# A change to a kernel

A Trainium2 kernel in raw Bass. Each change is traced through the code before it is run; then its result is given, and at the end why.

## The inputs

From the reference program:

~~~python
kernel_name = 'mk_dlrm_tower_d1_rec_r8_1bdcd7'
~~~

The reference program's inputs, by name, type and shape:

~~~text
dense_ctx: float32 [1024, 16]
ids: int32 [1024, 39]
tbl_0: float32 [1250, 16]
tbl_1: float32 [1250, 16]
tbl_2: float32 [12500, 16]
tbl_3: float32 [1000, 16]
tbl_4: float32 [12500, 16]
tbl_5: float32 [1000, 16]
tbl_6: float32 [1000, 16]
tbl_7: float32 [1250, 16]
tbl_8: float32 [1000, 16]
tbl_9: float32 [12500, 16]
tbl_10: float32 [1250, 16]
tbl_11: float32 [1250, 16]
tbl_12: float32 [1000, 16]
tbl_13: float32 [12500, 16]
tbl_14: float32 [1000, 16]
tbl_15: float32 [1000, 16]
tbl_16: float32 [12500, 16]
tbl_17: float32 [1250, 16]
tbl_18: float32 [1000, 16]
tbl_19: float32 [1250, 16]
tbl_20: float32 [12500, 16]
tbl_21: float32 [125000, 16]
tbl_22: float32 [1000, 16]
tbl_23: float32 [12500, 16]
tbl_24: float32 [12500, 16]
tbl_25: float32 [1250, 16]
tbl_26: float32 [12500, 16]
tbl_27: float32 [1250, 16]
tbl_28: float32 [12500, 16]
tbl_29: float32 [125000, 16]
tbl_30: float32 [125000, 16]
tbl_31: float32 [12500, 16]
tbl_32: float32 [125000, 16]
tbl_33: float32 [125000, 16]
tbl_34: float32 [1250, 16]
tbl_35: float32 [12500, 16]
tbl_36: float32 [125000, 16]
tbl_37: float32 [125000, 16]
tbl_38: float32 [12500, 16]
W_top1: float32 [272, 512]
b_top1: float32 [512]
W_top2: float32 [512, 256]
b_top2: float32 [256]
W_top3: float32 [256, 1]
L0_rec_w0: float32 [39, 39, 128]
L0_rec_w1: float32 [39, 64, 128]
L0_rec_w2: float32 [39, 64, 128]
L0_rec_b0: float32 [128]
L0_rec_b1: float32 [128]
L0_rec_b2: float32 [128]
~~~

## The kernel

This version passes the check below. Parts that the changes do not touch are left out, as marked.

~~~python
import concourse.bass as bass
from concourse import mybir
from contextlib import ExitStack
BATCH, FIELDS, DIM = 1024, 39, 16
LAYER = 128
NEXT = LAYER // 2
BLOCK = 64
BLOCKS = BATCH // BLOCK
COLS = BLOCK * DIM
BANK = 512
PAIRS = (FIELDS + 1) // 2
SHIFTS = FIELDS // 2 + 1
PER = 3
T0 = -(-SHIFTS // PER)
T1 = -(-FIELDS * NEXT // 128)
ROWS0 = PER * FIELDS
LAST0 = (SHIFTS - PER * (T0 - 1)) * FIELDS
REPEATS = 5
SROWS = REPEATS * FIELDS
STEP = 2 * T1 + T0
REST = T1 - T0
SHIFT = [11 * t % FIELDS for t in range(T1)]
TWIN = T1 - 1
assert sorted((SHIFT[t] + 25 * half) % FIELDS for t in range(T1) for half in range(2)) == sorted([0] + [*range(FIELDS)])
TOP1, TOP2 = 512, 256
TILES1, TILES2 = TOP1 // 128, TOP2 // 128
HALVES = BATCH // BANK
HI_AT, HI2_AT, LO_AT, COPY_AT = 0, 32, 64, 96
DENSE_ROWS = LO_AT + DIM
KINDS = ["GFFGFFF", "GFDGF" * 2 + "GFHGF" + "GFDGF", "GFFGF" + "GFFGD" + "GFHGF" + "GFDGF"]
SHORT = 12
TILES = [list(range(T0)),
         list(range(T0)) + list(range(T0, T0 + 5)) + [TWIN] + list(range(T0 + 5, TWIN)),
         list(range(T0, T1)) + list(range(T0))]
assert all(ts[SHORT] == TWIN for ts in TILES[1:])
assert all(k.count("H") == 1 and k[SHORT] == "H" for k in KINDS[1:])
END_KINDS = KINDS
FIRST_KINDS = "DFFDFFF"
SPLITS = [[t for t, ks in enumerate(zip(*both)) if set(ks) & set("GD")] + [t for t, ks in enumerate(zip(*both)) if "H" in ks]
          for both in zip(KINDS, END_KINDS)]
FULLS = [[t for t, ks in enumerate(zip(*both)) if "F" in ks] for both in zip(KINDS, END_KINDS)]
SPLIT_AT = [0, len(SPLITS[0]), len(SPLITS[0]) + len(SPLITS[1])]
FULL_AT = [0, len(FULLS[0]), len(FULLS[0]) + len(FULLS[1])]
N_SPLIT = sum(map(len, SPLITS))
N_FULL = sum(map(len, FULLS))
PRODS, PARTS = 6, 4
CHUNKS = [(0, 7), (7, 13), (13, PAIRS - 2)]
ALONE = PAIRS - 2
ORDER = [(1, t) for t in range(T1)] + [(0, t) for t in range(T0)] + [(2, t) for t in range(T1)]
L1, L0, L2 = 0, T1, T1 + T0
AT = [L0, L1, L2]
PROLOGUE = -1
LAST = BLOCKS - 1
def rows(l, t):
    if l == 0:
        return ROWS0 if t < T0 - 1 else LAST0
    return 128
def field_at(l, t, p):
    shift = SHIFT[TILES[l][t]]
    if l and TILES[l][t] == TWIN:
        p = p % NEXT
    return (p + shift) % FIELDS
def tile_slot(parity, tile):
    return parity * T0 + tile if tile < T0 else T0 + tile
def is_step(n, m):
    return isinstance(n, int) and n == m
def in_end(n):
    return isinstance(n, int) and n >= LAST - 1
def order(n):
    tiles = list(ORDER)
    for step, first in ((PROLOGUE, L0), (0, L1)):
        if is_step(n, step):
            tiles[first:first + 2] = [tiles[first + 1], tiles[first]]
    return tiles
def kinds_of(n):
    table = END_KINDS if in_end(n) else KINDS
    if is_step(n, PROLOGUE):
        table = [FIRST_KINDS] + KINDS[1:]
    return [table[l][t] for l, t in order(n)]
def before(n):
    return n - 1 if isinstance(n, int) and n > 0 else None
def kind(n, j):
    return kinds_of(n)[j] if j >= 0 else kinds_of(before(n))[STEP + j]
def executed(n):
    js = range(L0, L2) if is_step(n, PROLOGUE) else range(STEP)
    return [j for j in js if not (is_step(n, LAST) and L0 <= j < L2)]
def begun(n, kinds):
    prologue = sum(k in kinds for k in FIRST_KINDS)
    of_step = sum(k in kinds for ks in KINDS for k in ks)
    if in_end(n):
        return prologue + (LAST - 1) * of_step + (n - LAST + 1) * sum(k in kinds for ks in END_KINDS for k in ks)
    return n * of_step + prologue
def reached(n, j, kinds):
    if is_step(n, PROLOGUE):
        return sum(kind(n, i) in kinds for i in range(L0, j + 1))
    if j < 0:
        return begun(n, kinds) - sum(kind(n, i) in kinds for i in range(j + 1, 0))
    return begun(n, kinds) + sum(kind(n, i) in kinds for i in executed(n) if i <= j)
def earlier(n, j):
    return [i for i in reversed(executed(n)) if i < j] + list(range(-1, -STEP - 1, -1))
def product_slot(j):
    return j % PRODS
def product_before(n, j):
    return next(i for i in earlier(n, j) if product_slot(i % STEP) == product_slot(j))
def part_slot(n, j):
    if j < 0:
        return part_slot(before(n), STEP + j)
    return sum(k != "F" for k in kinds_of(n)[:j]) % PARTS
def parts_before(n, j):
    return next(i for i in earlier(n, j) if kind(n, i) != "F" and part_slot(n, i) == part_slot(n, j))
def first_held(n, l):
    return next(j for j in range(AT[l], AT[l] + T1) if kind(n, j) in "DH")
def build(nc, ids, base, table, w0, w0t, w1, w2, b0, b1, b2, dense, wt1, bt1, wt2, bt2, wt3, out):
    f32, f32r, i32 = mybir.dt.float32, mybir.dt.float32r, mybir.dt.int32
    ALU = mybir.AluOpType
    ACT = mybir.ActivationFunctionType
    AX = mybir.AxisListType
    x0_rows = nc.dram_tensor("x0_rows", [BLOCKS, SROWS, COLS], f32, kind="Internal").ap()
    with ExitStack() as ctx:
        def sb(name, shape, dt=f32):
            return ctx.enter_context(nc.sbuf_tensor(name, shape, dt))
        def ps(name):
            return ctx.enter_context(nc.psum_tensor(name, [128, COLS], f32))
        def sem(name):
            return ctx.enter_context(nc.semaphore(name))
# ... lines 126 to 129 left out
        emb = [sb(f"emb{p}", [128, PAIRS * DIM]) for p in range(2)]
        stack_at = nc.sbuf_base
        x0_stack = sb("x0_stack", [128, COLS])
        SLOTS = 2 * T0 + REST
# ... lines 134 to 151 left out
        STAGED = -(-(N_SPLIT + len(FULLS[0]) + T0) * LAYER // COLS)
# ... lines 153 to 155 left out
        w0t_stage = stage[:, N_SPLIT + len(FULLS[0]):N_SPLIT + len(FULLS[0]) + T0, :]
# ... lines 157 to 173 left out
        first_written = sem("first_written")
# ... lines 175 to 177 left out
        rows_gathered = [sem(f"rows_gathered{p}") for p in range(2)]
        rows_written = sem("rows_written")
        rows_repeated = sem("rows_repeated")
        stack_loaded = sem("stack_loaded")
        stack_copied = sem("stack_copied")
        tile_loaded = [sem(f"tile_loaded{q}") for q in range(SLOTS)]
        w0_loaded = sem("w0_loaded")
        w0_cleared = sem("w0_cleared")
# ... lines 186 to 216 left out
        block = ctx.enter_context(nc.Block())
        def each_step(eng, step):
            step(0, 0)
            step(1, 1)
            with eng.Fori(1, BLOCKS // 2 - 2) as g:
                step(2 * g, 0)
                step(2 * g + 1, 1)
            for n in range(BLOCKS - 4, BLOCKS):
                step(n, n % 2)
        def top_bank(layer, c, m):
            bank = lambda z, i: z[:, i * BANK:(i + 1) * BANK]
            free, busy = accumulator(0, LAST % 2), accumulator(1, LAST % 2)
            if layer == 3:
                return bank(busy, c)
            places = ((free, xk[0]), (busy, xk[1])) if layer == 1 else ((free,), (xk[0],))
            return bank(places[c][m // 2], m % 2)
        def past_end(n, ahead):
            return isinstance(n, int) and n + ahead > LAST
        def gathered(m, parity):
            return 8 * PAIRS * (m + 2 - parity) - (1 - parity) * 16 * (PAIRS - 1)
        FIRST_WRITES = 16 * (REPEATS * len(CHUNKS) + 2)
        def accumulator(l, parity):
            return acc[1 - parity if l == 0 else parity]
        def held(n, parity, j):
            l = order(n)[j][0]
            if kind(n, j) not in "DH" or l == 0 or l == 2 and past_end(n, 1):
                return prod[:, product_slot(j), :]
            return xk[1] if l == 1 else accumulator(0, parity)
        @block.sync
        def _(sp):
            def load_weights():
                n = len(SPLITS[0])
                sp.dma_start(w_stage[0:ROWS0, 0:n, :], w0[:, 0:n, :]).then_inc(w0_loaded, 16)
                sp.dma_start(w0f_stage[0:ROWS0, 0:len(FULLS[0]) - 1, :], w0[:, n:T0 - 1, :]).then_inc(w0_loaded, 16)
                sp.dma_start(w0f_stage[0:LAST0, len(FULLS[0]) - 1, :], w0[0:LAST0, T0 - 1, :]).then_inc(w0_loaded, 16)
                sp.dma_start(w0t_stage[0:ROWS0, 1:T0 - 1, :], w0t[:, 1:T0 - 1, :]).then_inc(w0_loaded, 16)
                sp.dma_start(w0t_stage[0:LAST0, T0 - 1, :], w0t[0:LAST0, T0 - 1, :]).then_inc(w0_loaded, 16)
                sp.wait_ge(w0_cleared, 1)
                sp.dma_start(w0t_stage[FIELDS:ROWS0, 0, :], w0t[FIELDS:ROWS0, 0, :]).then_inc(w0_loaded, 16)
                for l, b in enumerate((b0, b1, b2)):
                    sp.dma_start(bias[:, l:l + 1], b).then_inc(bias_loaded, 16)
                for l, w in ((1, w1), (2, w2)):
                    n, f = len(SPLITS[l]), len(FULLS[l])
                    sp.dma_start(w_stage[:, SPLIT_AT[l]:SPLIT_AT[l] + n, :],
                                 w[0:n * 128, :].rearrange("(t p) s -> p t s", p=128)).then_inc(w12_loaded, 16)
                    sp.dma_start(wfull[:, FULL_AT[l]:FULL_AT[l] + f, :],
                                 w[n * 128:, :].rearrange("(t p) s -> p t s", p=128)
                                 ).then_inc(w12_loaded, 16)
            def load_top():
                sp.dma_start(wt1_sb[0:NEXT, 0, :], wt1[NEXT:2 * NEXT, :]).then_inc(top_loaded, 16)
                sp.dma_start(wt1_sb[NEXT:128, 0, :], wt1[0:NEXT, :]).then_inc(top_loaded, 16)
                sp.dma_start(wt1_sb[:, 1, :], wt1[128:256, :]).then_inc(top_loaded, 16)
                sp.dma_start(wt2_sb, wt2.rearrange("(t p) n -> p t n", p=128)).then_inc(top_loaded, 16)
                sp.dma_start(wt3_sb[:, :], wt3).then_inc(top_loaded, 16)
# ... lines 271 to 273 left out
                for at in (HI_AT, HI2_AT, COPY_AT):
                    sp.dma_start(dense_sb[at:at + DIM, 0:BATCH], dense).then_inc(top_loaded, 16)
                for at in (HI_AT, HI2_AT, LO_AT):
                    sp.dma_start(wt1d_sb[at:at + DIM, :], wt1[256:256 + DIM, :]).then_inc(top_loaded, 16)
            def rows_ap(m, row, dims):
                return bass.AP(x0_rows.tensor, (m * SROWS + row) * COLS, dims)
            def write_rows(m, parity):
                sp.wait_ge(rows_gathered[parity], gathered(m, parity))
                sp.nop(nofuse=True)
                sp.dma_start(rows_ap(m, 0, [[DIM, 128], [2 * COLS, PAIRS - 1], [1, DIM]]),
                             emb[parity][:, 0:(PAIRS - 1) * DIM].rearrange("p (i d) -> p i d", d=DIM)
                             ).then_inc(rows_written, 16)
                sp.dma_start(rows_ap(m, FIELDS - 1, [[DIM, BLOCK], [1, DIM]]),
                             emb[parity][0:BLOCK, (PAIRS - 1) * DIM:PAIRS * DIM]).then_inc(rows_written, 16)
            def repeat_rows(m):
                sp.wait_ge(rows_written, 2 * 16 * m)
                sp.nop(nofuse=True)
                sp.dma_start(rows_ap(m, FIELDS, [[COLS, FIELDS], [FIELDS * COLS, REPEATS - 1], [1, COLS]]),
                             rows_ap(m, 0, [[COLS, FIELDS], [0, REPEATS - 1], [1, COLS]])
                             ).then_inc(rows_repeated, 16)
            def load_stack(m):
                sp.wait_ge(rows_repeated, 16 * m)
                sp.nop(nofuse=True)
                for g in range(PER):
                    sp.dma_start(x0_stack[g * FIELDS:(g + 1) * FIELDS, :], rows_ap(m, g, [[COLS, FIELDS], [1, COLS]])
                                 ).then_inc(stack_loaded, 16)
            def load_tile(m, parity, tile):
                slot = tile_slot(parity, tile)
                if tile == TWIN:
                    for half in range(2):
                        sp.dma_start(x0_tiles[half * NEXT:(half + 1) * NEXT, slot, :],
                                     rows_ap(m, SHIFT[tile], [[COLS, NEXT], [1, COLS]])
                                     ).then_inc(tile_loaded[slot], 16)
                else:
                    sp.dma_start(x0_tiles[:, slot, :], rows_ap(m, SHIFT[tile], [[COLS, 128], [1, COLS]])
                                 ).then_inc(tile_loaded[slot], 16)
            def write_first():
                for (start, stop), here in zip(CHUNKS, first_gathered):
                    sp.wait_ge(here, 16 * (stop - start + (start == 0)))
                    for r in range(REPEATS):
                        sp.dma_start(rows_ap(0, r * FIELDS + 2 * start, [[DIM, 128], [2 * COLS, stop - start], [1, DIM]]),
                                     emb[0][:, start * DIM:stop * DIM].rearrange("p (i d) -> p i d", d=DIM)
                                     ).then_inc(first_written, 16)
                    if start == 0:
                        sp.dma_start(rows_ap(0, FIELDS - 1, [[DIM, BLOCK], [FIELDS * COLS, REPEATS], [1, DIM]]),
                                     emb[0][0:BLOCK, (PAIRS - 1) * DIM:PAIRS * DIM].unsqueeze(1).to_broadcast([BLOCK, REPEATS, DIM])
                                     ).then_inc(first_written, 16)
                sp.wait_ge(rows_gathered[0], gathered(0, 0))
                sp.dma_start(rows_ap(0, 2 * ALONE, [[DIM, 128], [FIELDS * COLS, REPEATS], [1, DIM]]),
                             emb[0][:, ALONE * DIM:(ALONE + 1) * DIM].unsqueeze(1).to_broadcast([128, REPEATS, DIM])
                             ).then_inc(first_written, 16)
            sp.dma_start(block_idx[0][:, :], ids[:, 0:PAIRS]).then_inc(first_ids_loaded, 16)
            sp.dma_start(rows_idx[:, :], ids).then_inc(ids_loaded, 16)
            sp.dma_start(base_sb[:, :], base).then_inc(ids_loaded, 16)
            load_weights()
            write_first()
            sp.wait_ge(first_written, FIRST_WRITES)
            for tile in (1, 0, *range(2, T1)):
                if tile_slot(0, tile) == SLOTS - STAGED:
                    sp.wait_ge(wlo_ready, 3)
                load_tile(0, 0, tile)
            write_rows(1, 1)
            repeat_rows(1)
            sp.wait_ge(product_ready, T0)
            load_stack(1)
            for tile in range(T0):
                load_tile(1, 1, tile)
            WRITE_AFTER = 9
            def step(n, parity):
                if not past_end(n, 1):
                    for t in range(REST):
                        sp.wait_ge(product_ready, reached(n, L2 + t, "FDGH"))
                        sp.nop(nofuse=True)
                        load_tile(n + 1, 1 - parity, TILES[2][t])
                        if t == WRITE_AFTER and not past_end(n, 2):
                            write_rows(n + 2, parity)
                if not past_end(n, 2):
                    repeat_rows(n + 2)
                    load_stack(n + 2)
                    for t in range(REST, T1):
                        sp.wait_ge(product_ready, reached(n, L2 + t, "FDGH"))
                        sp.nop(nofuse=True)
                        load_tile(n + 2, parity, TILES[2][t])
                elif not past_end(n, 1):
                    sp.wait_ge(product_ready, reached(n, STEP - 1, "FDGH"))
                    load_top()
            each_step(sp, step)
            sp.wait_ge(y_ready, 2)
            sp.dma_start(out.rearrange("b o -> o b"), y_sb).then_inc(y_stored, 16)
            sp.wait_ge(y_stored, 16)
        @block.gpsimd
        def _(pool):
            def take_indices(m, parity, reuse=True):
                if reuse:
                    pool.wait_ge(rows_gathered[parity], gathered(m - 2, parity))
                pool.nop(nofuse=True)
                nc.gpsimd.tensor_copy(block_idx[parity][:, :], rows_idx[:, bass.ds(m * PAIRS, PAIRS)]
                                      ).then_inc(idx_ready, 1)
                pool.wait_ge(idx_ready, m + 1)
                if is_step(m, 2):
                    pool.wait_ge(first_written, FIRST_WRITES)
                elif reuse:
                    pool.wait_ge(rows_written, 2 * 16 * (m - 2))
                pool.nop(nofuse=True)
            def gather(parity, start, stop, done=None):
                for i in range(start, stop):
                    pool.indirect_dma_start(
                        out=emb[parity][:, i * DIM:(i + 1) * DIM], out_offset=None, in_=table,
                        in_offset=bass.IndirectOffsetOnAxis(ap=block_idx[parity][:, i:i + 1], axis=0),
                    ).then_inc(done or rows_gathered[parity], 16)
            def subtract(n, j):
                r = rows(*order(n)[j])
                pool.wait_ge(hi_ready, reached(n, j, "DGH"))
                nc.gpsimd.tensor_tensor(lo[0:r, product_slot(j), :], prod[0:r, product_slot(j), :],
                                        hi[0:r, part_slot(n, j), :].bitcast(f32), ALU.subtract).then_inc(lo_ready_g, 1)
            pool.wait_ge(first_ids_loaded, 32)
            nc.gpsimd.tensor_tensor(block_idx[0][:, :], block_idx[0][:, :], first_base[:, :], ALU.add
                                    ).then_inc(idx_ready, 1)
            pool.wait_ge(idx_ready, 1)
            gather(0, PAIRS - 1, PAIRS, first_gathered[0])
            for (start, stop), here in zip(CHUNKS, first_gathered):
                gather(0, start, stop, here)
            gather(0, ALONE, ALONE + 1)
            pool.wait_ge(ids_loaded, 32)
            nc.gpsimd.tensor_tensor(rows_idx[:, :], rows_idx[:, :], base_sb[:, :], ALU.add).then_inc(idx_added, 1)
            pool.wait_ge(idx_added, 1)
            take_indices(1, 1, reuse=False)
            gather(1, 0, PAIRS)
            def layer(n, l, m=None, parity=0, gathers=(0, 0)):
                tiles = [j for j in range(AT[l], AT[l] + len(KINDS[l])) if kind(n, j) == "G"]
                start, stop = gathers
                between = max(1, len(tiles) - (4 if l == 2 else 0))
                for i, j in enumerate(tiles):
                    subtract(n, j)
                    if m is not None and i < between:
                        gather(parity, start + i * (stop - start) // between,
                               start + (i + 1) * (stop - start) // between)
            GATHERS = {1: (0, 8), 0: (8, 12), 2: (12, PAIRS)}
            take_indices(2, 0)
            layer(0, 1, 2, 0, GATHERS[1])
            def step(n, parity):
                m = None if past_end(n, 2) else n + 2
                if not past_end(n, 1):
                    layer(n, 0, m, parity, GATHERS[0])
                layer(n, 2, m, parity, GATHERS[2])
                if not past_end(n, 1):
                    m = None if past_end(n, 3) else n + 3
                    if m is not None:
                        take_indices(m, 1 - parity)
                    layer(n + 1, 1, m, 1 - parity, GATHERS[1])
            with pool.Fori(0, (BLOCKS - 3) // 2) as g:
                step(2 * g, 0)
                step(2 * g + 1, 1)
            for n in range((BLOCKS - 3) // 2 * 2, BLOCKS):
                step(n, n % 2)
        @block.scalar
        def _(act):
            def copy_stack(n):
                act.wait_ge(stack_loaded, PER * 16 * (n + 2))
                if not is_step(n, PROLOGUE):
                    act.wait_ge(product_ready, reached(n, L0 - 1, "FDGH"))
                nc.scalar.activation(xk[0][0:ROWS0, :], x0_stack[0:ROWS0, :], ACT.Copy).then_inc(stack_copied, 1)
            def relu(dst, src, l, first, last):
                return nc.scalar.activation(dst, src, ACT.Relu, bias=bias[first:last, l:l + 1])
            def evacuate(l, m, z, done, reuse=True):
                act.wait_ge(tile_used, done)
                if l == 0:
                    relu(xk[0][0:NEXT, :], z[0:NEXT, :], 0, 0, NEXT)
                    relu(xk[0][NEXT:128, :], z[0:NEXT, :], 0, 0, NEXT).then_inc(xk_ready[0], 1)
                    if reuse:
                        act.wait_ge(direct01_summed, m)
                    last = relu(direct01[NEXT:128, :], z[NEXT:128, :], 0, NEXT, 128)
                elif l == 1:
                    relu(xk[1][0:NEXT, :], z[NEXT:128, :], 1, NEXT, 128)
                    relu(xk[1][NEXT:128, :], z[NEXT:128, :], 1, NEXT, 128).then_inc(xk_ready[1], 1)
                    return
                else:
                    act.wait_ge(direct2_summed, m + 1)
                    last = relu(direct2[:, :], z[:, :], 2, 0, 128)
                last.then_inc(z_evacuated[l], 1)
            def evacuate_direct1(z):
                relu(direct01[0:NEXT, :], z[0:NEXT, :], 1, 0, NEXT).then_inc(z_evacuated[1], 1)
            def round_hi(n, parity, start, stop):
                for j in range(start, stop):
                    if kind(n, j) != "F":
                        r = rows(*order(n)[j])
                        act.wait_ge(product_ready, reached(n, j, "FDGH"))
                        if not is_step(n, PROLOGUE) or sum(k != "F" for k in kinds_of(n)[L0:j]) >= PARTS:
                            act.wait_ge(tile_used, reached(n, parts_before(n, j), "FDGH"))
                        nc.scalar.activation(hi[0:r, part_slot(n, j), :], held(n, parity, j)[0:r, :],
                                             ACT.Copy).then_inc(hi_ready, 1)
            def round_wt1():
                act.wait_ge(top_loaded, 13 * 16)
                nc.scalar.activation(wt1_hi, wt1_sb, ACT.Copy).then_inc(top_rounded, 1)
            def round_wt2():
                nc.scalar.activation(wt2_hi, wt2_sb, ACT.Copy).then_inc(top_rounded, 1)
            def copy_dense():
                nc.scalar.activation(dense_hi[COPY_AT:COPY_AT + DIM, 0:BATCH], dense_sb[COPY_AT:COPY_AT + DIM, 0:BATCH],
                                     ACT.Copy).then_inc(dense_rounded, 1)
            def round_dense():
                nc.scalar.activation(dense_r[0:LO_AT, 0:BATCH], dense_sb[0:LO_AT, 0:BATCH], ACT.Copy)
                nc.scalar.activation(wt1d_r[0:DENSE_ROWS, :], wt1d_sb[0:DENSE_ROWS, :], ACT.Copy
                                     ).then_inc(dense_rounded, 1)
            def round_logits(c):
                if c == 0:
                    act.wait_ge(top_split, 1)
                samples = slice(BLOCK + c * BANK, BLOCK + (c + 1) * BANK)
                act.wait_ge(direct01_summed, (c + 1) * BANK // BLOCK)
                nc.scalar.activation(logits_r[c][:, 0, 0:BANK], logit01[:, samples], ACT.Copy
                                     ).then_inc(logits_rounded, 1)
                act.wait_ge(direct2_summed, (c + 1) * BANK // BLOCK + 1)
                nc.scalar.activation(logits_r[c][:, 1, 0:BANK], logit2[:, samples], ACT.Copy
                                     ).then_inc(logits_rounded, 1)
            def relu_top1(c, start, stop):
                for m in range(start, stop):
                    act.wait_ge(top1_done, c * TILES1 + m + 1)
                    z = top_bank(1, c, m)
                    nc.scalar.activation(top1[c][:, m, :], z, ACT.Relu, bias=bt1_sb[:, m:m + 1])
                    nc.scalar.activation(top1_hi[c][:, m, :], z, ACT.Relu, bias=bt1_sb[:, m:m + 1]
                                         ).then_inc(top1_rounded, 1)
            def relu_top2(c):
                for m in range(TILES2):
                    act.wait_ge(top2_done, c * TILES2 + m + 1)
                    nc.scalar.activation(top2[:, m, c * BANK:(c + 1) * BANK], top_bank(2, c, m), ACT.Relu,
                                         bias=bt2_sb[:, m:m + 1]).then_inc(top2_ready, 1)
            def copy_y(c):
                act.wait_ge(y_done, c + 1)
                nc.scalar.activation(y_sb[:, c * BANK:(c + 1) * BANK], top_bank(3, c, 0)[0:1, :], ACT.Copy
                                     ).then_inc(y_ready, 1)
            act.dma_start(first_base[:, :], base[:, 0:PAIRS]).then_inc(first_ids_loaded, 16)
            act.sem_inc(z_evacuated[2], 1)
            for l in range(3):
                act.wait_ge((w0_summed, w12_loaded, w12_loaded)[l], (1, 64, 64)[l])
                n, r = len(SPLITS[l]), rows(l, 0)
                nc.scalar.activation(whi[0:r, SPLIT_AT[l]:SPLIT_AT[l] + n, :],
                                     w_stage[0:r, SPLIT_AT[l]:SPLIT_AT[l] + n, :], ACT.Copy).then_inc(whi_ready, 1)
            act.wait_ge(bias_loaded, 48)
            act.wait_ge(first_written, FIRST_WRITES)
            for g in range(PER):
                act.dma_start(x0_stack[g * FIELDS:(g + 1) * FIELDS, :],
                              bass.AP(x0_rows.tensor, g * COLS, [[COLS, FIELDS], [1, COLS]])).then_inc(stack_loaded, 16)
            copy_stack(PROLOGUE)
            round_hi(PROLOGUE, 1, L0, L2)
            evacuate(0, 0, accumulator(0, 1), T0, reuse=False)
            XK1_AFTER, DIRECT1_AFTER = 3, 4
            Z0_AFTER, Z2_AFTER = 5, 4
            TOP_AFTER, TOP1_AFTER = (9, 13), (9, 14)
            round_hi(0, 0, L1, L1 + Z2_AFTER)
            def step(n, parity):
                z1, z0, z2 = (accumulator(l, parity) for l in (1, 0, 2))
                if past_end(n, 1):
                    round_hi(n, parity, L1 + Z2_AFTER, L1 + TOP_AFTER[0])
                    round_wt1()
                    round_hi(n, parity, L1 + TOP_AFTER[0], L1 + TOP_AFTER[1])
                    copy_dense()
                    round_hi(n, parity, L1 + TOP_AFTER[1], L0)
                    round_dense()
                    round_logits(0)
                    evacuate(1, n, z1, reached(n, L0 - 1, "FDGH"))
                    evacuate_direct1(z1)
                    round_hi(n, parity, L2, L2 + TOP1_AFTER[0])
                    relu_top1(0, 0, 1)
                    round_hi(n, parity, L2 + TOP1_AFTER[0], L2 + TOP1_AFTER[1])
                    relu_top1(0, 1, 2)
                    round_hi(n, parity, L2 + TOP1_AFTER[1], STEP)
                    round_wt2()
                    relu_top1(0, 2, TILES1)
                    evacuate(2, n, z2, reached(n, STEP - 1, "FDGH"))
                    return
                round_hi(n, parity, L1 + Z2_AFTER, L0)
                copy_stack(n)
                round_hi(n, parity, L0, L0 + XK1_AFTER)
                evacuate(1, n, z1, reached(n, L0 - 1, "FDGH"))
                round_hi(n, parity, L0 + XK1_AFTER, L0 + DIRECT1_AFTER)
                evacuate_direct1(z1)
                round_hi(n, parity, L0 + DIRECT1_AFTER, L2 + Z0_AFTER)
                evacuate(0, n + 1, z0, reached(n, L2 - 1, "FDGH"))
                round_hi(n, parity, L2 + Z0_AFTER, STEP)
                round_hi(n + 1, 1 - parity, L1, L1 + Z2_AFTER)
                evacuate(2, n, z2, reached(n, STEP - 1, "FDGH"))
            each_step(act, step)
            round_logits(1)
            relu_top2(0)
            relu_top1(1, 0, TILES1)
            copy_y(0)
            relu_top2(1)
            copy_y(1)
        @block.vector
        def _(dve):
            nc.vector.memset(w0t_stage[:, 0, :], 0.0).then_inc(w0_cleared, 1)
            nc.vector.memset(direct2[:, :], 0.0).then_inc(direct2_cleared, 1)
            dve.wait_ge(direct2_cleared, 1)
            dve.wait_ge(w0_loaded, 6 * 16)
            n, f = len(SPLITS[0]), len(FULLS[0])
            nc.vector.tensor_tensor(wfull[0:ROWS0, 0:f - 1, :], w0f_stage[0:ROWS0, 0:f - 1, :],
                                    w0t_stage[0:ROWS0, n:T0 - 1, :], ALU.add)
            nc.vector.tensor_tensor(wfull[0:LAST0, f - 1, :], w0f_stage[0:LAST0, f - 1, :],
                                    w0t_stage[0:LAST0, T0 - 1, :], ALU.add)
            nc.vector.tensor_tensor(w_stage[0:ROWS0, 0:n, :], w_stage[0:ROWS0, 0:n, :],
                                    w0t_stage[0:ROWS0, 0:n, :], ALU.add).then_inc(w0_summed, 1)
            dve.wait_ge(w0_summed, 1)
            def split_weights(l):
                dve.wait_ge(whi_ready, l + 1)
                part = slice(SPLIT_AT[l], SPLIT_AT[l] + len(SPLITS[l]) - (l > 0))
                r = rows(l, 0)
                if l:
                    half = SPLIT_AT[l] + SPLITS[l].index(SHORT)
                    nc.vector.tensor_tensor(wlo[0:NEXT, half, :], w_stage[0:NEXT, half, :],
                                            whi[0:NEXT, half, :].bitcast(f32), ALU.subtract)
                    nc.vector.memset(wlo[NEXT:128, half, :].bitcast(f32), 0.0)
                nc.vector.tensor_tensor(wlo[0:r, part, :], w_stage[0:r, part, :], whi[0:r, part, :].bitcast(f32),
                                        ALU.subtract).then_inc(wlo_ready, 1)
            split_weights(0)
            def product(n, parity, j):
                l, t = order(n)[j]
                r = rows(l, t)
                if not is_step(n, PROLOGUE) or j - L0 >= PRODS:
                    dve.wait_ge(tile_used, reached(n, product_before(n, j), "FDGH"))
                tile = x0_tiles[0:r, tile_slot(1 - parity if l == 0 else parity, TILES[l][t]), :]
                in0, in1 = tile, xk[max(l - 1, 0)][0:r, :]
                nc.vector.tensor_tensor(held(n, parity, j)[0:r, :], in0, in1, ALU.mult).then_inc(product_ready, 1)
            def subtract(n, parity, j):
                r = rows(*order(n)[j])
                dve.wait_ge(hi_ready, reached(n, j, "DGH"))
                if kind(n, j) == "H":
                    half = hi[NEXT:128, part_slot(n, j), :]
                    nc.vector.tensor_tensor(half, held(n, parity, j)[NEXT:128, :], half.bitcast(f32),
                                            ALU.subtract).then_inc(lo_ready_d, 1)
                    return
                nc.vector.tensor_tensor(lo[0:r, product_slot(j), :], held(n, parity, j)[0:r, :],
                                        hi[0:r, part_slot(n, j), :].bitcast(f32), ALU.subtract).then_inc(lo_ready_d, 1)
            def tiles(n, parity, start, stop):
                delay = 1 if is_step(n, PROLOGUE) else 2
                for j in range(start, stop):
                    l, t = order(n)[j]
                    if l == 0:
                        if j == L0:
                            if not is_step(n, PROLOGUE):
                                sum_direct2(n)
                            dve.wait_ge(stack_copied, n + 2)
                        dve.wait_ge(tile_loaded[tile_slot(1 - parity, TILES[0][t])], 8 * (n + parity) + 16)
                    if j in (L1, L2):
                        dve.wait_ge(xk_ready[l - 1], n + 1)
                    if l == 1 and TILES[1][t] >= T0:
                        dve.wait_ge(tile_loaded[tile_slot(parity, TILES[1][t])],
                                    (32 if TILES[1][t] == TWIN else 16) * (n + 1))
                    if l == 1 and j == first_held(n, 1):
                        dve.wait_ge(product_ready, reached(n, -1, "FDGH"))
                    elif kind(n, j) in "DH" and not (l == 2 and j == first_held(n, 2)):
                        dve.wait_ge(lo_ready_d, reached(n, j, "DH") - 1)
                    if l == 2 and j == first_held(n, 2) and not past_end(n, 1):
                        dve.wait_ge(z_evacuated[0], n + 2)
                    product(n, parity, j)
                    if j - delay >= start and kind(n, j - delay) in "DH":
                        subtract(n, parity, j - delay)
                    if j == L1 + T1 // 2 and past_end(n, 1):
                        sum_direct2(n)
                    if j == L2 + 3:
                        dve.wait_ge(z_evacuated[1], n + 1)
                        sum_direct01(n)
                for j in range(stop - delay, stop):
                    if kind(n, j) in "DH":
                        subtract(n, parity, j)
            def clear_top(n):
                dve.wait_ge(product_ready, reached(n, -1, "FDGH"))
                nc.vector.memset(dense_sb[0:LO_AT, :], 0.0).then_inc(top_cleared, 1)
                nc.vector.memset(wt1d_sb[0:LO_AT, :], 0.0).then_inc(top_cleared, 1)
            def split_wt1():
                dve.wait_ge(top_rounded, 1)
                nc.vector.tensor_tensor(wt1_lo, wt1_sb, wt1_hi.bitcast(f32), ALU.subtract).then_inc(top_split, 1)
            def split_wt2():
                dve.wait_ge(top_rounded, 2)
                nc.vector.tensor_tensor(wt2_lo, wt2_sb, wt2_hi.bitcast(f32), ALU.subtract).then_inc(top_split, 1)
            def split_logits(c):
                samples = slice(BLOCK + c * BANK, BLOCK + (c + 1) * BANK)
                for i, logit in enumerate((logit01, logit2)):
                    dve.wait_ge(logits_rounded, 2 * c + i + 1)
                    nc.vector.tensor_tensor(logits_r[c][:, i, BANK:], logit[:, samples],
                                            logits_r[c][:, i, 0:BANK].bitcast(f32), ALU.subtract
                                            ).then_inc(logits_split[c], 1)
            def split_top1(c):
                for m in range(TILES1):
                    dve.wait_ge(top1_rounded, c * TILES1 + m + 1)
                    nc.vector.tensor_tensor(top1_lo[c][:, m, :], top1[c][:, m, :], top1_hi[c][:, m, :].bitcast(f32),
                                            ALU.subtract).then_inc(top1_split[c], 1)
            def split_dense():
                dve.wait_ge(dense_rounded, 2)
                lo_rows, copy = slice(LO_AT, LO_AT + DIM), slice(COPY_AT, COPY_AT + DIM)
                w_rows = slice(HI2_AT, HI2_AT + DIM)
                nc.vector.tensor_tensor(dense_r[lo_rows, 0:BATCH], dense_sb[copy, 0:BATCH],
                                        dense_hi[copy, 0:BATCH].bitcast(f32), ALU.subtract).then_inc(dense_split, 1)
                nc.vector.tensor_tensor(wt1d_r[w_rows, :], wt1d_sb[w_rows, :], wt1d_r[w_rows, :].bitcast(f32),
                                        ALU.subtract).then_inc(dense_split, 1)
            def sum_over_d(dst, src, column):
                return nc.vector.tensor_reduce(dst[:, bass.ds(column, BLOCK)],
                                               src[:, :].rearrange("p (s d) -> p s d", d=DIM), AX.X, ALU.add)
            def sum_direct01(m):
                sum_over_d(logit01, direct01, BLOCK * m + BLOCK).then_inc(direct01_summed, 1)
            def sum_direct2(n):
                dve.wait_ge(z_evacuated[2], n + 1)
                sum_over_d(logit2, direct2, BLOCK * n).then_inc(direct2_summed, 1)
            tiles(PROLOGUE, 1, L0, L2)
            split_weights(1)
            split_weights(2)
            def step(n, parity):
                if past_end(n, 1):
                    clear_top(n)
                    tiles(n, parity, L1, L0)
                    split_wt1()
                    split_dense()
                    split_logits(0)
                    tiles(n, parity, L2, STEP)
                    split_wt2()
                    split_top1(0)
                else:
                    tiles(n, parity, L1, STEP)
# ... lines 690 to 694 left out
        def _(pe):
            def contract(n, start, stop, z):
                columns = [slice(c * BANK, (c + 1) * BANK) for c in range(COLS // BANK)]
                def multiply(j, weights, part, first, last):
                    r = rows(*order(n)[j])
                    for c in columns:
                        for i, w in enumerate(weights):
                            mm = nc.tensor.matmul(z[:, c], w[0:r], part[0:r, c], start=first and i == 0,
                                                  stop=last and i == len(weights) - 1)
                    return mm
                def lo_part(j, tiles):
                    l, t = order(n)[j]
                    w = SPLIT_AT[l] + SPLITS[l].index(t)
                    part = hi[:, part_slot(n, j), :] if kind(n, j) == "H" else lo[:, product_slot(j), :]
                    if kind(n, j) in "DH":
                        pe.wait_ge(lo_ready_d, reached(n, j, "DH"))
                    else:
                        pe.wait_ge(lo_ready_g, reached(n, j, "G"))
                    multiply(j, [whi[:, w, :]] + [wlo[:, w, :]] * (kind(n, j) == "H"), part, False, False).then_inc(tile_used, tiles)
                assert kind(n, stop - 1) == "F"
                late = None
                for j in range(start, stop):
                    l, t = order(n)[j]
                    if j == stop - 1 and late is not None:
                        lo_part(late, 1)
                        late = None
                    if kind(n, j) == "F":
                        w = FULL_AT[l] + FULLS[l].index(t)
                        pe.wait_ge(product_ready, reached(n, j, "FDGH"))
                        mm = multiply(j, [wfull[:, w, :]], prod[:, product_slot(j), :], j == start, j == stop - 1)
                        if late is None:
                            mm.then_inc(tile_used, 1)
                        else:
                            lo_part(late, 2)
                            late = None
                    else:
                        w = SPLIT_AT[l] + SPLITS[l].index(t)
                        if kind(n, j) != "H":
                            pe.wait_ge(hi_ready, reached(n, j, "DGH"))
                            multiply(j, [whi[:, w, :], wlo[:, w, :]], hi[:, part_slot(n, j), :], j == start, False)
                        if late is not None:
                            lo_part(late, 1)
                        late = j
# ... lines 738 to 753 left out
            def top_layer2(c):
                if c == 0:
                    pe.wait_ge(top_split, 2)
                for m in range(TILES2):
                    ms = slice(m * 128, (m + 1) * 128)
                    z = top_bank(2, c, m)
                    for k in range(TILES1):
# ... lines 761 to 763 left out
                        nc.tensor.matmul(z, wt2_lo[:, k, ms], top1_hi[c][:, k, :], start=False, stop=False)
                        last = nc.tensor.matmul(z, wt2_hi[:, k, ms], top1_lo[c][:, k, :], start=False,
                                                stop=k == TILES1 - 1)
                    last.then_inc(top2_done, 1)
            def top_layer3(c):
                pe.wait_ge(top1_rounded, TILES1 + c + 1)
                for k in range(TILES2):
                    pe.wait_ge(top2_ready, c * TILES2 + k + 1)
                    last = nc.tensor.matmul(top_bank(3, c, 0)[0:1, :], wt3_sb[:, k:k + 1],
                                            top2[:, k, c * BANK:(c + 1) * BANK],
                                            start=(k == 0), stop=(k == TILES2 - 1))
                last.then_inc(y_done, 1)
            def warm_up(passes):
                at = SPLIT_AT[1]
                for i in range(passes):
                    nc.tensor.matmul(accumulator(0, 0)[:, 0:BANK], whi[:, at + i % 4, :],
                                     whi[:, at:at + BANK // LAYER, :].rearrange("p w s -> p (w s)"), start=True, stop=True)
            pe.wait_ge(wlo_ready, 1)
            pe.wait_ge(whi_ready, 3)
            pe.wait_ge(first_written, FIRST_WRITES)
            warm_up(16)
            contract(PROLOGUE, L0, L2, accumulator(0, 1))
            warm_up(12)
            pe.wait_ge(wlo_ready, 3)
            def step(n, parity):
                pe.wait_ge(z_evacuated[0], n + 1)
                contract(n, L1, L0, accumulator(1, parity))
                if not past_end(n, 1):
                    pe.wait_ge(z_evacuated[2], n + 1)
                    contract(n, L0, L2, accumulator(0, parity))
                else:
                    pe.wait_ge(z_evacuated[2], n + 1)
                    top_layer1(0)
                pe.wait_ge(z_evacuated[1], n + 1)
                contract(n, L2, STEP, accumulator(2, parity))
            each_step(pe, step)
            top_layer2(0)
            top_layer1(1)
# ... lines 802 to 804 left out
def kernel(**inputs):
# ... lines 806 to 809 left out
    def a(name):
        return np.asarray(inputs[name])
# ... lines 812 to 820 left out
    def by_tile(w, l):
        p = np.arange(128)
        return np.concatenate([w[field_at(l, t, p), p % NEXT] for t in SPLITS[l] + FULLS[l]])
# ... lines 824 to 845 left out
    aps = [nc.dram_tensor(n, v.shape, mb.dt.from_np(v.dtype), kind="ExternalInput").ap() for n, v in arrays.items()]
    out = nc.dram_tensor("out", (BATCH, 1), mb.dt.float32, kind="ExternalOutput").ap()
# ... lines 848 to 851 left out
~~~

## The check

Each version is built for the chip and then run in the instruction-level simulator with its race detector on. The run must end, and the outputs must be finite and agree with the reference within bounds. A version can fail by a data race, a semaphore race, a deadlock, NaN or inf, wrong values, a read of memory that it has not written, or a refusal by the build. The simulator fills memory that was never written with NaN and refuses most reads of bytes that still belong to an earlier tile. The race detector takes semaphore waits and drains, with what follows from them, as order. Queue order serves between TensorE's matmuls and transposes, except in the row-tile case below; on another engine it does not order a compute instruction's write after an earlier compute instruction's read, whatever the distance. It also counts as data races, when nothing orders them, two engines on one PSUM bank and 32-partition quadrant, reads included; two matmuls from different row tiles of one tiling mode into one bank and quadrant; and two Pool instructions in which different Q7 cores both read or both write the same 16 partitions, the cores being counted from each operand's start partition. A wait on an engine's compute instruction covers its earlier compute instructions. Most reads of SBUF or PSUM bytes last written under another tensor's name are refused, padding included.

## Change 1, to the kernel above

~~~diff
--- before.py
+++ after.py
@@ -27,7 +27,7 @@
 HALVES = BATCH // BANK
 HI_AT, HI2_AT, LO_AT, COPY_AT = 0, 32, 64, 96
 DENSE_ROWS = LO_AT + DIM
-KINDS = ["GFFGFFF", "GFDGF" * 2 + "GFHGF" + "GFDGF", "GFFGF" + "GFFGD" + "GFHGF" + "GFDGF"]
+KINDS = ["FGFGGFF", "DFGDGFFGFDGFHGGFDFGF", "GFGGFGDFGDGFHGFDGFFF"]
 SHORT = 12
 TILES = [list(range(T0)),
          list(range(T0)) + list(range(T0, T0 + 5)) + [TWIN] + list(range(T0 + 5, TWIN)),
@@ -35,16 +35,17 @@
 assert all(ts[SHORT] == TWIN for ts in TILES[1:])
 assert all(k.count("H") == 1 and k[SHORT] == "H" for k in KINDS[1:])
 END_KINDS = KINDS
-FIRST_KINDS = "DFFDFFF"
+FIRST_KINDS = KINDS[0].replace("G", "D")
 SPLITS = [[t for t, ks in enumerate(zip(*both)) if set(ks) & set("GD")] + [t for t, ks in enumerate(zip(*both)) if "H" in ks]
           for both in zip(KINDS, END_KINDS)]
 FULLS = [[t for t, ks in enumerate(zip(*both)) if "F" in ks] for both in zip(KINDS, END_KINDS)]
+SQUARE = (SPLITS[0] + FULLS[0]).index(0)
 SPLIT_AT = [0, len(SPLITS[0]), len(SPLITS[0]) + len(SPLITS[1])]
 FULL_AT = [0, len(FULLS[0]), len(FULLS[0]) + len(FULLS[1])]
 N_SPLIT = sum(map(len, SPLITS))
 N_FULL = sum(map(len, FULLS))
 PRODS, PARTS = 6, 4
-CHUNKS = [(0, 7), (7, 13), (13, PAIRS - 2)]
+CHUNKS = [(0, 9), (9, 15), (15, PAIRS - 2)]
 ALONE = PAIRS - 2
 ORDER = [(1, t) for t in range(T1)] + [(0, t) for t in range(T0)] + [(2, t) for t in range(T1)]
 L1, L0, L2 = 0, T1, T1 + T0
@@ -68,7 +69,7 @@
     return isinstance(n, int) and n >= LAST - 1
 def order(n):
     tiles = list(ORDER)
-    for step, first in ((PROLOGUE, L0), (0, L1)):
+    for step, first in ((0, L1),):
         if is_step(n, step):
             tiles[first:first + 2] = [tiles[first + 1], tiles[first]]
     return tiles
@@ -249,10 +250,12 @@
                 sp.dma_start(w_stage[0:ROWS0, 0:n, :], w0[:, 0:n, :]).then_inc(w0_loaded, 16)
                 sp.dma_start(w0f_stage[0:ROWS0, 0:len(FULLS[0]) - 1, :], w0[:, n:T0 - 1, :]).then_inc(w0_loaded, 16)
                 sp.dma_start(w0f_stage[0:LAST0, len(FULLS[0]) - 1, :], w0[0:LAST0, T0 - 1, :]).then_inc(w0_loaded, 16)
-                sp.dma_start(w0t_stage[0:ROWS0, 1:T0 - 1, :], w0t[:, 1:T0 - 1, :]).then_inc(w0_loaded, 16)
+                if SQUARE:
+                    sp.dma_start(w0t_stage[0:ROWS0, 0:SQUARE, :], w0t[:, 0:SQUARE, :]).then_inc(w0_loaded, 16)
+                sp.dma_start(w0t_stage[0:ROWS0, SQUARE + 1:T0 - 1, :], w0t[:, SQUARE + 1:T0 - 1, :]).then_inc(w0_loaded, 16)
                 sp.dma_start(w0t_stage[0:LAST0, T0 - 1, :], w0t[0:LAST0, T0 - 1, :]).then_inc(w0_loaded, 16)
                 sp.wait_ge(w0_cleared, 1)
-                sp.dma_start(w0t_stage[FIELDS:ROWS0, 0, :], w0t[FIELDS:ROWS0, 0, :]).then_inc(w0_loaded, 16)
+                sp.dma_start(w0t_stage[FIELDS:ROWS0, SQUARE, :], w0t[FIELDS:ROWS0, SQUARE, :]).then_inc(w0_loaded, 16)
                 for l, b in enumerate((b0, b1, b2)):
                     sp.dma_start(bias[:, l:l + 1], b).then_inc(bias_loaded, 16)
                 for l, w in ((1, w1), (2, w2)):
@@ -318,17 +321,16 @@
                         sp.dma_start(rows_ap(0, FIELDS - 1, [[DIM, BLOCK], [FIELDS * COLS, REPEATS], [1, DIM]]),
                                      emb[0][0:BLOCK, (PAIRS - 1) * DIM:PAIRS * DIM].unsqueeze(1).to_broadcast([BLOCK, REPEATS, DIM])
                                      ).then_inc(first_written, 16)
-                sp.wait_ge(rows_gathered[0], gathered(0, 0))
-                sp.dma_start(rows_ap(0, 2 * ALONE, [[DIM, 128], [FIELDS * COLS, REPEATS], [1, DIM]]),
-                             emb[0][:, ALONE * DIM:(ALONE + 1) * DIM].unsqueeze(1).to_broadcast([128, REPEATS, DIM])
-                             ).then_inc(first_written, 16)
             sp.dma_start(block_idx[0][:, :], ids[:, 0:PAIRS]).then_inc(first_ids_loaded, 16)
             sp.dma_start(rows_idx[:, :], ids).then_inc(ids_loaded, 16)
             sp.dma_start(base_sb[:, :], base).then_inc(ids_loaded, 16)
             load_weights()
             write_first()
             sp.wait_ge(first_written, FIRST_WRITES)
-            for tile in (1, 0, *range(2, T1)):
+            for g in range(PER):
+                sp.dma_start(x0_stack[g * FIELDS:(g + 1) * FIELDS, :], rows_ap(0, g, [[COLS, FIELDS], [1, COLS]])
+                             ).then_inc(stack_loaded, 16)
+            for tile in range(T1):
                 if tile_slot(0, tile) == SLOTS - STAGED:
                     sp.wait_ge(wlo_ready, 3)
                 load_tile(0, 0, tile)
@@ -338,7 +340,7 @@
             load_stack(1)
             for tile in range(T0):
                 load_tile(1, 1, tile)
-            WRITE_AFTER = 9
+            WRITE_AFTER = REST - 1
             def step(n, parity):
                 if not past_end(n, 1):
                     for t in range(REST):
@@ -399,16 +401,17 @@
             pool.wait_ge(idx_added, 1)
             take_indices(1, 1, reuse=False)
             gather(1, 0, PAIRS)
-            def layer(n, l, m=None, parity=0, gathers=(0, 0)):
+            def layer(n, l, m=None, parity=0, gathers=()):
                 tiles = [j for j in range(AT[l], AT[l] + len(KINDS[l])) if kind(n, j) == "G"]
-                start, stop = gathers
-                between = max(1, len(tiles) - (4 if l == 2 else 0))
+                assert m is None or sum(gathers) == 0 or len(gathers) == len(tiles)
+                start = 0 if l == 1 else sum(GATHERS[1]) if l == 0 else PAIRS - sum(GATHERS[2])
                 for i, j in enumerate(tiles):
                     subtract(n, j)
-                    if m is not None and i < between:
-                        gather(parity, start + i * (stop - start) // between,
-                               start + (i + 1) * (stop - start) // between)
-            GATHERS = {1: (0, 8), 0: (8, 12), 2: (12, PAIRS)}
+                    if m is not None:
+                        gather(parity, start, start + gathers[i])
+                        start += gathers[i]
+            GATHERS = [[0, 0, 0], [1, 0, 3, 1, 0, 1, 3], [0, 1, 0, 2, 1, 1, 1, 5]]
+            assert sum(map(sum, GATHERS)) == PAIRS
             take_indices(2, 0)
             layer(0, 1, 2, 0, GATHERS[1])
             def step(n, parity):
@@ -508,10 +511,10 @@
                 nc.scalar.activation(whi[0:r, SPLIT_AT[l]:SPLIT_AT[l] + n, :],
                                      w_stage[0:r, SPLIT_AT[l]:SPLIT_AT[l] + n, :], ACT.Copy).then_inc(whi_ready, 1)
             act.wait_ge(bias_loaded, 48)
-            act.wait_ge(first_written, FIRST_WRITES)
-            for g in range(PER):
-                act.dma_start(x0_stack[g * FIELDS:(g + 1) * FIELDS, :],
-                              bass.AP(x0_rows.tensor, g * COLS, [[COLS, FIELDS], [1, COLS]])).then_inc(stack_loaded, 16)
+            act.wait_ge(rows_gathered[0], gathered(0, 0))
+            act.dma_start(bass.AP(x0_rows.tensor, 2 * ALONE * COLS, [[DIM, 128], [FIELDS * COLS, REPEATS], [1, DIM]]),
+                          emb[0][:, ALONE * DIM:(ALONE + 1) * DIM].unsqueeze(1).to_broadcast([128, REPEATS, DIM])
+                          ).then_inc(first_written, 16)
             copy_stack(PROLOGUE)
             round_hi(PROLOGUE, 1, L0, L2)
             evacuate(0, 0, accumulator(0, 1), T0, reuse=False)
@@ -560,10 +563,10 @@
             copy_y(1)
         @block.vector
         def _(dve):
-            nc.vector.memset(w0t_stage[:, 0, :], 0.0).then_inc(w0_cleared, 1)
+            nc.vector.memset(w0t_stage[:, SQUARE, :], 0.0).then_inc(w0_cleared, 1)
             nc.vector.memset(direct2[:, :], 0.0).then_inc(direct2_cleared, 1)
             dve.wait_ge(direct2_cleared, 1)
-            dve.wait_ge(w0_loaded, 6 * 16)
+            dve.wait_ge(w0_loaded, (6 + (SQUARE > 0)) * 16)
             n, f = len(SPLITS[0]), len(FULLS[0])
             nc.vector.tensor_tensor(wfull[0:ROWS0, 0:f - 1, :], w0f_stage[0:ROWS0, 0:f - 1, :],
                                     w0t_stage[0:ROWS0, n:T0 - 1, :], ALU.add)
@@ -781,7 +784,7 @@
             pe.wait_ge(wlo_ready, 1)
             pe.wait_ge(whi_ready, 3)
             pe.wait_ge(first_written, FIRST_WRITES)
-            warm_up(16)
+            warm_up(22)
             contract(PROLOGUE, L0, L2, accumulator(0, 1))
             warm_up(12)
             pe.wait_ge(wlo_ready, 3)
~~~

### Trace

1. The diff, hunk by hunk.
 - `KINDS` gets new patterns for the three layers.
 - `FIRST_KINDS` becomes `KINDS[0]` with G replaced by D; `SQUARE` is added; `CHUNKS` is resized.
 - `order` loses the prologue swap and keeps only the swap at step 0, `L1`.
 - sync: `w0t_stage` loads are split around `SQUARE`; the ALONE write leaves `write_first`; the first `x0_stack` load moves here; tile order becomes `range(T1)`; `WRITE_AFTER = REST - 1`.
 - gpsimd: `GATHERS` becomes per-tile counts.
 - scalar: the ALONE write to `x0_rows` moves here.
 - vector: the memset uses `SQUARE`; the `w0_loaded` threshold changes.
 - tensor: `warm_up(22)`.

2. Constants: T0=7, T1=20, STEP=47, REST=13, L1=0, L0=20, L2=27. Each new string has the right length (7, 20, 20), with one H at index 12 in layers 1 and 2. All three end in F, so `assert kind(n, stop - 1) == "F"` holds. G counts are 3, 7 and 8, matching the lengths of the three `GATHERS` lists; the sums 0+9+11=20 equal `PAIRS`.

3. Are the layer-0 weights loaded whole? `SPLITS[0]`=[1,3,4] and `FULLS[0]`=[0,2,5,6], so `SQUARE`=3. The `w0t_stage` loads cover columns 0:3, 4:6, 6 (78 rows) and 3 (rows 39:117); rows 0:39 of column 3 come from the memset. `w0_loaded` gets three increments for w0 and four for w0t: 7*16=112, and the wait is `(6 + (SQUARE > 0)) * 16`=112. The sums read columns 3:6 and 6 (78 rows) for `wfull` and 0:3 for `w_stage`, all written. The host packing of w0 and w0t is left out.

4. Does staging or space move? `STAGED` was ceil(37*128/1024)=5 and is now ceil(38*128/1024)=5, so the `wlo_ready` wait still falls at tile 15. N_SPLIT goes 25 to 27 and N_FULL 22 to 20. The allocations are left out, so no total can be formed; growth in the weight tiles is small.

5. First block's writes. Chunk waits are 16*(9+1)=160, 96 and 48, matching the gathers. `FIRST_WRITES`=16*17=272: sync gives 15+1, scalar gives the ALONE write. Scalar waits `gathered(0, 0)`=16 on `rows_gathered[0]`; block 2's gathers cannot fill it, since `take_indices(2, 0)` waits for the same 16 first and then for `FIRST_WRITES` before `emb[0]` is overwritten. Scalar reaches its DMA after `w0_summed`, `w12_loaded` and `bias_loaded`, all fed by sync's `load_weights`, which precedes sync's wait for 272. No cycle there. `copy_stack(PROLOGUE)` waits 48 on `stack_loaded`, and sync's three loads supply it.

6. Does the tensor queue release the prologue tiles correctly? The kinds at j=20..26 are F D F D D F F. `tile_used` would gain 1 (j=20), 2 (j=22 with late 21), 1 (late 21's successor, 23, at j=24), 2 (j=25 with late 24) and 1 (j=26), a total of 7=T0. That agrees with `evacuate(0, 0, accumulator(0, 1), T0, ...)`, provided every lo part arrives.

7. Do the lo parts arrive? In `tiles(PROLOGUE, 1, L0, L2)` on vector, `delay = 1`. Each D tile other than the exceptions first meets `dve.wait_ge(lo_ready_d, reached(n, j, "DH") - 1)`, then `product(n, parity, j)`, and only then `subtract(n, parity, j - delay)`. By hand:
 - j=20, F: product.
 - j=21, D: wait 1-1=0; product. Tile 20 is F, so no subtract.
 - j=22, F: product, then subtract(21), which brings `lo_ready_d` to 1.
 - j=23, D: wait 2-1=1, met; product. Tile 22 is F, so no subtract.
 - j=24, D: wait 3-1=2. Only subtract(21) has been issued. Subtract(23) stands after `product(n, parity, 24)` in the same queue.

8. Can anything else raise `lo_ready_d` to 2? The printed increments are the two in vector's `subtract`; pool's `subtract` raises `lo_ready_g`. Does j=24 escape the wait? The first branch needs `l == 1`, and the `elif` excludes only layer 2's first held tile; here l=0 and the kind is D, so it applies. The Trainium skill describes VectorE's queue as strict FIFO, so the later subtract cannot pass the wait. Vector stands at j=24 for ever.

9. What did the old string do? "DFFDFFF" with the old swap gave F D F D F F F: D at 21 and 23 only, with subtract(21) issued at j=22. The spacing was enough for a delay of 1; the new adjacent pair 23, 24 is not.

10. Is there a second instance? At step 0 the remaining swap gives F D G D, D at j=1 and 3, with `delay = 2`. At j=2, tile 0 is F. At j=3 the wait is 3+2-1=4, while the three prologue subtracts give 3 and subtract(1) comes after product 3. The same self-wait would occur there. In later steps layer 1 has D or H at 0,3,9,12,16 and layer 2 at 6,9,12,15, all at least 3 apart, so those are clear.

11. Remaining places. `WRITE_AFTER`=12 puts `write_rows(n + 2)` after the last REST load of the step; it depends on gathers after layer 2's tile 16, whose inputs are already loaded, so it adds no cycle. `warm_up(22)` reads `whi` columns 3:7, written by scalar before `whi_ready` reaches 3; it stays in `accumulator(0, 0)`, away from the prologue's bank pair.

12. Weighing: the prologue self-wait at j=24 does not depend on timing and comes before any output. Its consequence is that products 24 to 26, the tensor contraction and `xk_ready[0]` never complete. A build refusal over unseen allocations is a minor possibility. The forecast is a hang of the vector queue in the prologue.

Verdict before the run: it deadlocks (chance of passing: 2 in 100).

### Result

The version deadlocked.

~~~text
DeadlockException: Deadlock detected!
simulate(): machine quiescent with 49 timeline(s) still parked — deadlock:
  core 0 I-111: parked on SemWait { wait: SyncWait { sync_type: semaphore, id: 146, ant_name: Some("wlo_ready"), wait_mode: sem_ge_imm, wait_value: Some(3), wait_reg: None }, receive_overhead_ns: 0 }
  core 0 I-1169: parked on SemWait { wait: SyncWait { sync_type: semaphore, id: 151, ant_name: Some("hi_ready"), wait_mode: sem_ge_imm, wait_value: Some(5), wait_reg: None }, receive_overhead_ns: 35 }
  core 0 I-1775: parked on SemWait { wait: SyncWait { sync_type: semaphore, id: 150, ant_name: Some("product_ready"), wait_mode: sem_ge_imm, wait_value: Some(5), wait_reg: None }, receive_overhead_ns: 8 }
  core 0 I-2772: parked on SemWait { wait: SyncWait { sync_type: semaphore, id: 152, ant_name: Some("lo_ready_d"), wait_mode: sem_ge_imm, wait_value: Some(2), wait_reg: None }, receive_overhead_ns: 7 }
[cut]
~~~

## Trying a fix

Steps 7 and 10 found it: I-2772, parked on `lo_ready_d` for 2, is vector before product 24. Layer 0 products own `prod` slots and need no such wait. Step 0 shares `xk[1]`, so its wait stays and subtract(1) must precede product 3.

~~~diff
--- before.py
+++ after.py
@@ -607,5 +607,5 @@
                                         hi[0:r, part_slot(n, j), :].bitcast(f32), ALU.subtract).then_inc(lo_ready_d, 1)
             def tiles(n, parity, start, stop):
-                delay = 1 if is_step(n, PROLOGUE) else 2
+                delay = 1 if is_step(n, PROLOGUE) or is_step(n, 0) else 2
                 for j in range(start, stop):
                     l, t = order(n)[j]
@@ -623,5 +623,5 @@
                     if l == 1 and j == first_held(n, 1):
                         dve.wait_ge(product_ready, reached(n, -1, "FDGH"))
-                    elif kind(n, j) in "DH" and not (l == 2 and j == first_held(n, 2)):
+                    elif l and kind(n, j) in "DH" and not (l == 2 and j == first_held(n, 2)):
                         dve.wait_ge(lo_ready_d, reached(n, j, "DH") - 1)
                     if l == 2 and j == first_held(n, 2) and not past_end(n, 1):
~~~

Products 23 and 24 use slots 5 and 0, first rewritten in step 0 after `xk_ready[0]`, which follows all seven prologue tiles, so dropping the layer 0 wait opens no overwrite. In step 0 a delay of 1 puts subtract(1) after product 2, and the wait for 4 before product 3 is met. Later steps keep a delay of 2. The remaining risk is a race or a packing error in left-out lines that the deadlock hid; a pass is likelier. Chance of passing: 82 in 100.

The patched version passed the check.

The run confirms that both self-waits are gone and that the whole change passes; neither hunk was tested alone, and the patched version was not run on a chip. It cures the fault. The layer 0 wait guarded no shared buffer, while step 0 keeps its wait on `xk[1]`. It gives up some slack: each subtract in step 0 follows one product later instead of two. No printed line shows another place to mend.

## Why change 1 failed

The deciding rule is the code's queue order with the Trainium skill's strict FIFO for VectorE: a wait cannot be met by an increment queued behind it. A chip would hang too (not run). The kernel before the change had the same wait, but its prologue order FDFDFFF put an F between the two D tiles, and in step 0 the D tiles of layer 1 stood at j=2, 7 and 17, with the H at 12, far enough apart for a delay of 2.

The trace in hindsight. Steps 7 and 8 decided it, and the message prints that same wait. Step 10 found the second self-wait, at step 0, j=3; no run reached it unpatched, and the patched version avoids it with a delay of 1 in that step. The space doubt of steps 4 and 12 is settled: the build produced a program that ran. Step 4 rested on left-out allocations and step 3 left the host packing open; the patched version, which touches neither, passed and supports them.

To carry over. When a change reorders tile kinds, for each wait on a semaphore that the same in-order engine raises, check that the increments it needs are issued before it, using the loop's delay and the shortest gap between such tiles, in the prologue, the first step and the later steps separately.
